# A change to a kernel

A Trainium2 kernel in Tile. Each change is traced through the code before it is run; then its result is given, and at the end why.

## The inputs

From the reference program:

~~~python
kernel_name = 'mk_gnn_resnorm_d1_gnn_r8_d3ed68'
~~~

The reference program's inputs, by name, type and shape:

~~~text
x: float32 [12500, 256]
src: int32 [212500]
dst: int32 [212500]
L0_gnn_W_gc: float32 [256, 256]
L0_gnn_b_gc: float32 [256]
L0_gnn_W_res: float32 [256, 256]
L0_gnn_b_res: float32 [256]
L0_gnn_Wg: float32 [256, 64]
L0_gnn_bg: float32 [64]
L0_gnn_w1: float32 [64, 256, 512]
L0_gnn_b1: float32 [64, 512]
L0_gnn_w2: float32 [64, 512, 256]
L0_gnn_b2: float32 [64, 256]
L0_gnn_gamma: float32 [256]
L0_gnn_beta: float32 [256]
~~~

## The kernel

This version passes the check below. Parts that the changes do not touch are left out, as marked.

~~~python
import heapq
from contextlib import ExitStack
import concourse.bass as bass
import concourse.tile as tile
from concourse import mybir
from concourse._compat import with_exitstack
F32 = mybir.dt.float32
F16 = mybir.dt.float16
BF16 = mybir.dt.bfloat16
I32 = mybir.dt.int32
U32 = mybir.dt.uint32
AF = mybir.ActivationFunctionType
# ... lines 13 to 16 left out
P = 128
N = 12500
D = 256
H = 512
E = 64
CAP = 1024
EPS = 1e-5
M = 212500
NT = (N + P - 1) // P
NP = NT * P
# ... lines 27 to 34 left out
SW = 78
SEG = -(-EC // SW)
RK = 8
GR = 12
# ... lines 39 to 44 left out
MC = UG * GR
SKIP = L - GR * P
BITS = SKIP.bit_length()
LAST = M - HE - (NL - 1) * L
assert LAST <= GR * P
ROWS = MC - (GR - -(-LAST // P))
# ... lines 51 to 53 left out
NPW = 2 * NP // PW
# ... lines 55 to 59 left out
ET = 56
NOWHERE = 2 * NP
# ... lines 62 to 76 left out
TU = 16
TA = 52
NA = TA * P
ZR = NP - NA
TOKENS_A = [
# ... lines 82 to 91 left out
SIZES_B = [TOKENS_B[r] for r in ORDER_B]
MOST_A = TOKENS_A[0] * TU
assert MOST_A <= 4 * P
WIDE = 3
RPE = CAP // P
NSLOT = E * RPE
WROW = 2 * H + 4 * D + 4
OUTSIDE = 1000000.0
GROUPS = [(t, 7) for t in range(0, 91, 7)] + [(91, 6)]
# ... lines 101 to 105 left out
def pieces_of(sizes, most):
    parts = []
    for i, size in enumerate(sizes):
        tiles = -(-size * TU // P)
        k = -(-tiles // most)
        b = 0
        for j in range(k):
            m = (tiles - b + k - j - 1) // (k - j)
            parts.append((i, b, min(m * P, size * TU - b * P)))
            b += m
    return parts
# ... lines 117 to 134 left out
):
    nc = tc.nc
    V, S, T, GP = nc.vector, nc.scalar, nc.tensor, nc.gpsimd
# ... lines 138 to 141 left out
    dram = ctx.enter_context(tc.tile_pool(name="dram", bufs=1, space=DRAM))
    const = ctx.enter_context(tc.tile_pool(name="const", bufs=1))
# ... lines 144 to 146 left out
    xw_d = dram.tile([ZR, DL], F32, name="xw_d")
    oa_d = dram.tile([sum(TOKENS_A) * TU, D], F32, name="oa_d")
    og_d = dram.tile([E * CAP + P, D], F32, name="og_d")
    acc_d = dram.tile([1 + NPW, P, PW], F32, name="acc_d")
    z_d = dram.tile([2 * ZR + E * CAP, D], F32, name="z_d")
# ... lines 152 to 163 left out
    route = ctx.enter_context(tc.tile_pool(name="route", bufs=1))
    total = route.tile([P, E], F32)
    tables = route.tile([P, 2, 2, NSLOT], I32)
    snd = route.tile([P, NSLOT], BF16)
    total_a = route.tile([P, E], F32)
    slot_a = route.tile([P, NSLOT], I32)
# ... lines 170 to 177 left out
    slot, sorted_ = tables[:, 0], tables[:, 1]
    flat = tables.rearrange("p a b c -> p (a b c)")
    accp = ctx.enter_context(tc.tile_pool(name="acc", bufs=1))
    acc = accp.tile([P, 2 * NP], F32)
    acc2 = acc.rearrange("p (h n) -> p h n", h=2)
    xs = acc.rearrange("p (t d) -> p t d", d=D)
    edge_stack = ctx.enter_context(ExitStack())
    edge = edge_stack.enter_context(tc.tile_pool(name="edge", bufs=1))
# ... lines 186 to 199 left out
    def hot(o, v2, n, g, lane_b):
        p = v2.shape[0]
        V.tensor_tensor(
# ... lines 203 to 207 left out
            op=ALU.is_equal,
# ... lines 209 to 222 left out
        of = [(y[s * up : s * up + r, :n], slice(s * n, (s + 1) * n)) for s in range(sides)]
# ... lines 224 to 228 left out
    ps2 = sums.enter_context(tc.tile_pool(name="s_ps2", bufs=2, space=PSUM))
    ps1 = sums.enter_context(tc.tile_pool(name="s_ps1", bufs=1, space=PSUM))
    inner = sums.enter_context(ExitStack())
    one = inner.enter_context(tc.tile_pool(name="s_one", bufs=1))
    hp = inner.enter_context(tc.tile_pool(name="s_hot", bufs=5))
    sp2 = inner.enter_context(tc.tile_pool(name="s_out", bufs=2))
    tab = ps1.tile([P, NSLOT], F32, name="tab")
# ... lines 236 to 246 left out
    line = line_stack.enter_context(tc.tile_pool(name="line", bufs=1))
# ... lines 248 to 256 left out
    def piece(i, n=1):
        return acc[:, i * PW : (i + n) * PW]
# ... lines 259 to 262 left out
    def scrap_of(n):
# ... lines 264 to 266 left out
        assert scrap_at <= MC
        return v
    def scrap_f(n):
# ... lines 270 to 272 left out
        assert scrap_r_at <= MC
# ... lines 274 to 302 left out
    GP.iota(
        lane_b, pattern=[[1, P]], base=0, channel_multiplier=0,
        allow_small_or_imprecise_dtypes=True,
    )
    diff = const.tile([P, P], I32)
    GP.iota(diff, pattern=[[1, P]], base=0, channel_multiplier=-1)
    place = const.tile([P, SW], F32)
    GP.iota(
        place, pattern=[[1, SW]], base=1, channel_multiplier=0,
        allow_small_or_imprecise_dtypes=True,
    )
    part_i = const.tile([P, 1], I32)
    GP.iota(part_i, pattern=[[1, 1]], base=0, channel_multiplier=1)
    slots = const.tile([P, NSLOT], F16)
    GP.iota(
        slots, pattern=[[1, NSLOT]], base=0, channel_multiplier=0,
        allow_small_or_imprecise_dtypes=True,
    )
    a = 0
    for b in sorted(set(TOKENS_A), reverse=True):
        n = TOKENS_A.count(b)
        GP.iota(
            from_a[:, a : a + n], pattern=[[b * TU, n]], base=sum(TOKENS_A[:a]) * TU,
            channel_multiplier=0, allow_small_or_imprecise_dtypes=True,
        )
        a += n
    for k, sizes in enumerate((TOKENS_A, TOKENS_B)):
        for b in set(sizes):
            a, n = sizes.index(b), sizes.count(b)
            GP.memset(room[:, k, a : a + n], float(b * TU))
    GP.iota(cen[:, :HG], pattern=[[H_STEP, HG]], base=0, channel_multiplier=0)
    GP.iota(cen[:, HG:], pattern=[[L_STEP, NL]], base=L_FROM << 8, channel_multiplier=0)
    idents = const.tile([P, 2 * P], F32)
    ident = idents[:, :P]
    V.tensor_scalar(ident, diff, 0.0, None, op0=ALU.is_equal)
    V.tensor_copy(idents[:, P:], ident)
    ident_b = scrap_of(64).bitcast(BF16)
    V.tensor_scalar(ident_b, diff, 0.0, None, op0=ALU.is_equal)
# ... lines 341 to 344 left out
    before = const.tile([P, P], BF16)
    V.tensor_scalar(before, diff, 0.0, None, op0=ALU.is_gt)
# ... lines 347 to 357 left out
    V.tensor_scalar(steps, diff, 1.0, -0.5, op0=ALU.is_equal, op1=ALU.mult)
    V.scalar_tensor_tensor(steps, ident, 0.5, steps, op0=ALU.mult, op1=ALU.add)
    wrap = const.tile([P, P], F32)
    V.tensor_scalar(wrap, diff, float(1 - P), 0.5, op0=ALU.is_equal, op1=ALU.mult)
# ... lines 362 to 364 left out
    GP.memset(zero, 0.0)
# ... lines 366 to 373 left out
    second = [(t, n) for t, n in GROUPS if t >= ET] + [(NT - 1, 1)]
# ... lines 375 to 380 left out
    for k, to in enumerate((src_col, rel)):
# ... lines 382 to 388 left out
    GP.iota(
        place.rearrange("p (s c) -> p s c", c=SW), pattern=[[0, SEG], [1, SW]], base=1,
        channel_multiplier=0, allow_small_or_imprecise_dtypes=True,
# ... lines 392 to 398 left out
    assert len(lent_rows) == EX and EX % RR == 0
# ... lines 400 to 408 left out
    def first_row(c):
        GP.indirect_dma_start(
# ... lines 411 to 433 left out
    V.scalar_tensor_tensor(key, dst_t, float(P), place, op0=ALU.mult, op1=ALU.add)
# ... lines 435 to 437 left out
    V.tensor_tensor(key, key, ends, op=ALU.mult)
# ... lines 439 to 468 left out
    V.tensor_single_scalar(some_i, top_i, 14, op=ALU.arith_shift_right)
# ... lines 470 to 498 left out
    V.tensor_single_scalar(cen, cen, 8, op=ALU.arith_shift_right)
    V.tensor_scalar(lim[:, 0], cen, float(-SL), 0.0, op0=ALU.add, op1=ALU.max)
    V.tensor_scalar_min(lim[:, 0], lim[:, 0], float(N - W))
    V.tensor_scalar(lim[:, 1], cen, float(SL), float(N - W), op0=ALU.add, op1=ALU.min)
# ... lines 503 to 541 left out
    def found(v):
        for j in range(4):
            c = 4 * v + j
            V.scalar_tensor_tensor(
                hit, lane[:, :NT], hi[:, c : c + 1], looked[(v + 1) % 2][:, j],
                op0=ALU.is_equal, op1=ALU.mult, accum_out=fac[:, c : c + 1],
# ... lines 548 to 574 left out
    def check_windows():
        junk = raw[:, 2 * EC + EC // 2 : 2 * EC + EC // 2 + HC]
        for k, (lim_of, op) in enumerate(((0.0, ALU.is_lt), (float(W), ALU.is_ge))):
# ... lines 578 to 599 left out
    def lend(n, dt, of=None):
# ... lines 601 to 604 left out
    o_his = [lend(G * NT // 2, BF16).rearrange("p (k c) -> p k c", c=NT) for _ in range(2)]
    o_los = [lend(GD * P // 2, BF16).rearrange("p (k c) -> p k c", c=P) for _ in range(2)]
    assert spot <= 3 * PW
    l_out = [late[:NL, k * GR * P : (k + 1) * GR * P] for k in range(2)]
    spot = 2 * GR * P
    s_los = [
        lend(GA * P // 2, BF16, late[:EP]).rearrange("p (k c) -> p k c", c=P) for _ in range(2)
    ]
    digs = [lend(CK * G, I32, late[:EP]) for _ in range(2)]
    hi2s = [lend(CK * G, BF16, late[:EP]).rearrange("p (k b) -> p k b", b=2) for _ in range(2)]
    lo2s = [
        lend(CK * GD, BF16, late[:EP]).rearrange("p (k g b) -> p k g b", g=GD, b=2)
        for _ in range(2)
    ]
    nbs = [lend(CK * GA, F32, late[:EP]).rearrange("p (k g) -> p k g", g=GA) for _ in range(2)]
# ... lines 620 to 624 left out
    assert spot <= 4 * PW
# ... lines 626 to 640 left out
    def marking():
        ops = []
        def each(f, a=0):
            for s, e in spans(a):
                ops.append(lambda s=s, e=e: f(s, e))
# ... lines 646 to 652 left out
        ops.append(first)
        ops.append(lambda: V.tensor_scalar(
            at_w, l_dst, n0_lane[:NL], 255.0, op0=ALU.subtract, op1=ALU.min
        ))
        each(lambda a, b: V.tensor_tensor(
            is_self[:, a:b], l_src[:, a:b], l_dst[:, a:b], op=ALU.is_equal
        ))
        each(lambda a, b: V.tensor_tensor(
            again[:, a:b], l_dst[:, a:b], l_dst[:, a - 1 : b - 1], op=ALU.is_equal
# ... lines 662 to 665 left out
        ops.append(lambda: V.scalar_tensor_tensor(
# ... lines 667 to 669 left out
        for i, (lim_of, op) in enumerate(((0.0, ALU.is_lt), (float(W), ALU.is_ge))):
            ops.append(lambda i=i, lim_of=lim_of, op=op: V.tensor_scalar(
# ... lines 672 to 680 left out
        def fit():
            V.tensor_scalar(
                fits[:, 1:2], fit_p, float(LAST - L), 0.0, op0=ALU.add, op1=ALU.is_gt
# ... lines 684 to 686 left out
        ops.append(fitting)
        ops.append(lambda: V.memset(is_self, 1.0))
        ops.append(lambda: V.tensor_tensor_scan(
            before_, is_self, left[:, :L], 0.0, op0=ALU.mult, op1=ALU.add
        ))
        ops.append(fit)
# ... lines 693 to 696 left out
        each(lambda a, b: V.scalar_tensor_tensor(
            l_buf[:, a:b], left[:, a + 1 : b + 1], float(MARK), at_w[:, a:b],
            op0=ALU.mult, op1=ALU.add,
        ))
        each(lambda a, b: V.scalar_tensor_tensor(
            l_w[:, a:b], l_w[:, a:b], float(2 * MARK), l_buf[:, a:b],
            op0=ALU.mult, op1=ALU.add,
        ))
        ops.append(lambda: V.tensor_scalar_min(l_b, before_, float(SKIP)))
# ... lines 706 to 709 left out
        ops.append(lambda: V.tensor_scalar_add(l_b, left[:, :L], -1.0))
# ... lines 711 to 715 left out
        by = 1 << bit
# ... lines 717 to 732 left out
    def lag_at(t):
        return min(LAG if t < CA else LAG_B, max(1, (ROWS - 10 - t) // 12))
    def at_row(c, f):
        heapq.heappush(todo, (c, len(given_at), f))
        given_at.append(c)
# ... lines 738 to 740 left out
    def take(name, t, f):
        queue[name].append(f)
        if len(queue[name]) == 1:
            later(t, f)
    def give(name, t, k=0.5):
        queue[name].pop(0)
# ... lines 747 to 755 left out
    turning, to_turn = [0], []
    def hold(t, f):
        to_turn.append(f)
        next_turn(t)
    def next_turn(t):
        while to_turn and turning[0] < 2:
            turning[0] += 1
            to_turn.pop(0)(t)
# ... lines 764 to 770 left out
    def one_hot(c):
        assert c < laid_to[0]
# ... lines 773 to 775 left out
        if c < NE:
            o_last[u] = V.tensor_scalar(
                o_of[u][:, j], lane, rel[:, c : c + 1], fac[:, c : c + 1],
                op0=ALU.is_equal, op1=ALU.mult,
            )
        else:
            o_last[u] = V.tensor_scalar(
                o_of[u][:, j], lane, rel[:, c : c + 1], None,
                op0=ALU.is_equal, op1=ALU.add, accum_out=o_sum[:, c % 16 : c % 16 + 1],
            )
    def row(c):
        g, j = divmod(c, GR)
        last = j == GR - 1 or c == ROWS - 1
        u, k = divmod(c, RR)
        h_row, turn_of = place_of(c)
        if c >= EA + EX:
            i = GP.indirect_dma_start(
# ... lines 793 to 797 left out
            if k == 0 and turn_of in row_last:
                sync(i, row_last.pop(turn_of))
# ... lines 800 to 809 left out
        if m == 0:
            sync(i, o_last.pop(v))
        if m == OR - 1:
            del o_of[v]
# ... lines 814 to 818 left out
    def own(g):
        if g < HG:
            return
        if (g - HG) % 4 == 0:
            n = min(4, UG - g)
            own_begins["from"] = g
            _, own_begins["n0"] = nc.values_load_multi_w_load_instructions(
# ... lines 826 to 833 left out
    def out_of(g, n, t):
# ... lines 835 to 837 left out
        p = p_of.pop(g)
# ... lines 839 to 844 left out
    def add_own(g, s, p, t):
        V.scalar_tensor_tensor(
            s[:, :D], own_of.pop(g), s[:, D:], p[:, :D], op0=ALU.mult, op1=ALU.add
# ... lines 848 to 855 left out
    begun, added, started, nodes_go = [0], [0], [-100], [False]
    BETWEEN = 12
    def to_nodes(g, q, t):
        if g % 4 == 0:
            n = min(4, UG - g)
            _, r = nc.values_load_multi_w_load_instructions(
# ... lines 862 to 878 left out
    def begin_nodes(t):
        ready = NT if added[0] == UG else first_node(added[0]) // P
        while begun[0] < NT:
            n = 2
            if begun[0] + n > ready:
                break
            between = max(6, min(BETWEEN, 2 * lag_at(t) + 2))
            at = max(t, started[0] + (3 * BETWEEN + 4 if begun[0] == TA else between))
            started[0] = at
            if at > t:
                at_row(at, lambda t, t0=begun[0], n=n: nodes(t0, n, t))
            else:
                nodes(begun[0], n, t)
            begun[0] += n
    xts = {}
    def fetch(t0):
# ... lines 895 to 897 left out
        xt = xts[t0] = two.tile([P, 2, DL], F32, name="xt", bufs=3)
        if t0 < TA:
            xt, of = xt[:, :, :D], x[t0 * P : t0 * P + (n - 1) * P + r]
        else:
            assert t0 in made and (t0 < NT - 2 or NT - 1 in made)
            of = xw_d[t0 * P - NA : t0 * P - NA + (n - 1) * P + r]
        S.dma_start(xt[:r, :n], of.rearrange("(t p) d -> p t d", p=r))
    made = set()
# ... lines 906 to 942 left out
    def nodes(t0, n, t):
        r = rows(t0)
        fetch(t0 + n)
        xt = xts.pop(t0)
        early = t0 < TA
        v = {}
        def of(name, shape, dt=F32, bufs=None):
            v[name] = two.tile(shape, dt, name=name, bufs=bufs or 3)
# ... lines 951 to 966 left out
        def turned(t):
            q = v.pop("q").rearrange("p (i k n) -> p i k n", i=2, k=2)
            S.copy(of("xT", [P, 2, 2, P], bufs=2)[:, :n, :, :r], q[:, :n, :, :r])
# ... lines 970 to 1005 left out
        def best(t):
# ... lines 1007 to 1024 left out
            for j in range(n):
                V.tensor_scalar(
                    o1[:r, j], lane_b[:r, :E], ix[:r, j, 0:1], None, op0=ALU.is_equal
                )
                V.scalar_tensor_tensor(
                    both[:r, j], lane_b[:r, :E], ix[:r, j, 1:2], o1[:r, j],
                    op0=ALU.is_equal, op1=ALU.add,
# ... lines 1032 to 1065 left out
        def ranks(t):
            for i in range(n):
# ... lines 1068 to 1072 left out
                for k in range(2):
                    V.scalar_tensor_tensor(
                        junk[:r], lane[:r, :E], v["ix"][:r, i, k : k + 1], ahead[:r],
                        op0=ALU.is_equal, op1=ALU.mult, accum_out=v["rk"][:r, i, k : k + 1],
# ... lines 1077 to 1084 left out
        def codes(t):
# ... lines 1086 to 1091 left out
            V.scalar_tensor_tensor(
                of("lo", [P, 2, 2])[:r, :n], blk[:r, :n], float(-P), rk[:r, :n],
# ... lines 1094 to 1096 left out
            V.tensor_scalar(
                code[:r, :n], blk[:r, :n], float(RPE), OUTSIDE, op0=ALU.is_ge, op1=ALU.mult
            )
            V.tensor_add(code[:r, :n], code[:r, :n], blk[:r, :n])
            V.scalar_tensor_tensor(
                code[:r, :n], ix[:r, :n], float(RPE), code[:r, :n], op0=ALU.mult, op1=ALU.add
# ... lines 1103 to 1109 left out
        def entries(i, k, t):
            at = two.tile([P, NSLOT], BF16, name="at", bufs=4)
            V.tensor_scalar(
                at[:r], slots[:r], v["code"][:r, i, k : k + 1], None, op0=ALU.is_equal
            )
            lo = v["lo"][:r, i, k : k + 1]
            vals = two.tile([P, 2, P], BF16, name="vals", bufs=4)
            V.tensor_scalar(
                vals[:r, 0], lane_b[:r], lo, float(P * (1 + t0 + i + k * NT)),
                op0=ALU.is_equal, op1=ALU.mult,
            )
            V.tensor_scalar(
                vals[:r, 1], lane_b[:r], lo, part[:r], op0=ALU.is_equal, op1=ALU.mult
            )
            later(t, lambda t: enter(i, k, at, vals, t))
        def enter(i, k, at, vals, t):
            for m in range(2):
                T.matmul(
                    tab, vals[:r, m], at[:r],
                    start=t0 + i in (0, TA) and k + m == 0,
                    stop=t0 + i in (TA - 1, NT - 1) and k + m == 2,
                )
            if t0 + i == TA - 1 and k == 1:
                at_row(t + 2, pass_a)
        (scale if early else begin)(t)
    at = 0
    def strip(n, k=1, dt=F32):
        nonlocal at
        v = []
        for _ in range(k):
            if at < NA < at + n:
                at = NP
            v.append((acc[:, at : at + n]).bitcast(dt))
            at += n
        assert at <= NP + NA
        return v
    h1_a = strip(4 * MOST_A, 2)
    xT_a = strip(2 * MOST_A, 2)
    (base_a,), (ix_at,), b1_a = strip(E), strip(8), strip(4, 2)
    w1_a, xg_a = strip(2 * H), strip(D2)
    w1_a, w2_a = w1_a + strip(2 * H), strip(4 * D, 2)
    bb_a = strip(D, 2)
    yo_a = strip(D, 3)
    (found_a,) = strip(8 * E)
    xg_a += strip(D2, 6)
    ix_at = ix_at.rearrange("p (k t) -> p k t", k=2)
# ... lines 1156 to 1162 stand in the diff
    def order_b():
        spot = 0
        def one(shape):
            nonlocal spot
            v = found_a[: shape[0], spot : spot + shape[1]]
            spot += shape[1]
            return v
        ord_p = hp_a[:1, : 2 * E].rearrange("p (k e) -> p k e", k=2)
        order_of(one, total, room[:, 1], ord_p, exp_b, over_b, True)
        V.tensor_add(over_n, over_a, over_b)
    def order_of(one, total, room, ord_p, exp, over, by_turns=False):
        junk, cnt, pos, perm = one([E, E]), one([E, 1]), one([E, 2]), one([E, E])
        V.scalar_tensor_tensor(
            junk, total[:E], 1.0, ident[:E, :E], op0=ALU.mult, op1=ALU.mult, accum_out=cnt
        )
        V.tensor_scalar(
            junk, total[:E], cnt, None, op0=ALU.is_gt, op1=ALU.add, accum_out=pos[:, 0:1]
        )
        V.scalar_tensor_tensor(
            junk, total[:E], cnt, below[:E], op0=ALU.is_equal, op1=ALU.mult,
            accum_out=pos[:, 1:2],
        )
        V.tensor_add(pos[:, 0:1], pos[:, 0:1], pos[:, 1:2])
        V.tensor_scalar(perm, lane[:E, :E], pos[:, 0:1], None, op0=ALU.is_equal)
        V.tensor_copy(pos[:, 0:1], part[:E])
        V.tensor_scalar_min(pos[:, 1:2], cnt, float(CAP))
        for k in range(2):
            T.matmul(ord_p[:, k], pos[:, k : k + 1], perm, start=True, stop=True)
        first, to = ord_p[:, 0], [exp[:, k] for k in range(2)]
        if by_turns:
            first = first.rearrange("p (h e) -> p e h", h=2)
            to = [v.rearrange("p (e h) -> p e h", h=2) for v in to]
        V.tensor_copy(to[0], first)
        V.tensor_scalar_mul(to[1], first, float(RPE))
        more = one([1, E])
# ... lines 1198 to 1205 stand in the diff
        V.tensor_scalar(slot_a, node, float(-P), 0.0, op0=ALU.add, op1=ALU.max)
        V.memset(dense_a, 0)
        spot = 0
        def one(shape):
            nonlocal spot
            v = w1_a[1][: shape[0], spot : spot + shape[1]]
            spot += shape[1]
            return v
        junk, cnt, perm = order_of(
            one, total_a, room[:, 0], hp_a[:1, : 2 * E].rearrange("p (k e) -> p k e", k=2),
            exp_a, over_a,
        )
        V.scalar_tensor_tensor(
            junk, perm, 1.0, from_a, op0=ALU.mult, op1=ALU.mult, accum_out=cnt
        )
        V.tensor_scalar_mul(junk, ident[:E, :E], cnt)
        base_p = hp_a[:, 2 * E : 3 * E]
        T.matmul(base_p, ones_f[:E], junk, start=True, stop=True)
        V.tensor_copy(base_a, base_p)
        def look_up(a):
            for k in range(2):
                for i in range(4):
                    V.scalar_tensor_tensor(
                        found_a[:, (4 * k + i) * E : (4 * k + i + 1) * E], lane[:, :E],
                        ix_a[:, k, a + i : a + i + 1], base_a,
                        op0=ALU.is_equal, op1=ALU.mult, accum_out=ix_at[:, k, i : i + 1],
                    )
            V.tensor_tensor(ix_at, ix_at, rk_a[:, :, a : a + 4], op=ALU.add)
            V.tensor_scalar_min(
                pos_a[:, :, a : a + 4], ix_at, float(sum(TOKENS_A) * TU - 1)
            )
        for a in range(0, TA, 4):
            at_row(t + 60 + 2 * a, lambda t, a=a: look_up(a))
        shares = [
            (8 * max(0.386, 0.001667 * m), 2.0 * -(-m // P)) for _, _, m in parts_a
        ]
        cost = [a + b for a, b in zip(
            [h for h, _ in shares] + [0.0], [0.0] + [o for _, o in shares]
        )]
        first = t + 34
        step = (END_A - 20 - first) / sum(cost)
        regs, done = {}, set()
        begins_at = []
        c = first
        for v in cost:
            begins_at.append(c)
            c += v * step
        begins_at.append(c)
# ... lines 1254 to 1256 left out
        def columns(q):
            i, b, m = parts_a[q]
            if i % 4 == 0:
                _, regs["sp", i // 4] = nc.values_load_multi_w_load_instructions(
# ... lines 1261 to 1272 left out
            if rest >= up:
                moves.append((0, up, 0, full + 1))
                if rest > up:
                    moves.append((up, rest, full, 1))
            else:
                if full:
                    moves.append((0, up, 0, full))
                if rest:
                    moves.append((0, rest, full, 1))
            if at and full:
                moves.append((up, P, 0, full))
            for p0, p1, k, n in moves:
                to, c = (p0 + at, g + k) if p0 < up else (p0 - up, g + k + 1)
                nc.sync.dma_start(
                    dense_a[to : to + p1 - p0, c : c + n],
                    slot_a[p0:p1, bass.ds(e * RPE + k, n)],
                )
        def weights(i):
            e = regs["sp", i // 4][i % 4]
            assert i < 2 or ("hidden", i - 2) in done
# ... lines 1293 to 1296 left out
        def weights_b(i):
            e = regs["sp", i // 4][i % 4]
            assert i < 2 or ("stored", i - 2) in done
# ... lines 1300 to 1313 left out
        def bring_rows(*q):
            to_bring.extend(q)
            while to_bring and len({*xg_at, *gathers_of(to_bring[0])}) <= len(xg_a):
                fetch_rows(to_bring.pop(0))
        def fetch_rows(q):
            for c in gathers_of(q):
                if c < turns[0]:
                    continue
                assert c == turns[0]
                g = xg_a[c % len(xg_a)]
                assert all(g is not v for v in xg_at.values())
                turns[0] += 1
                GP.indirect_dma_start(
# ... lines 1327 to 1332 left out
        def turn_rows(q, k0, t):
# ... lines 1334 to 1339 left out
            while a < to:
# ... lines 1341 to 1343 left out
                for c in range(2):
                    if p0:
                        assert w == 0
# ... lines 1347 to 1356 left out
            if to == end:
                for k in [k for k in xg_at if (k + 1) * P <= end]:
                    xg_at.pop(k)
                bring_rows()
            at_row(t + 3, lambda t: turned_rows(q, k0, w, by, t))
        def turned_rows(q, k0, w, by, t):
            assert q < 2 or ("hidden", q - 2, 3) in done
# ... lines 1364 to 1371 left out
        def hidden_a(q, j, t):
            i, b, m = parts_a[q]
            per = at_once(m)
            assert ("turned", q) in done and ("weights", i) in done
            assert all(k == q and l // per == j // per for k, l in hp_of)
            at = j % per * (4 * P // per)
# ... lines 1378 to 1386 left out
        def gelu_a(q, j):
            i, b, m = parts_a[q]
            assert q < 2 or ("last", q - 2) in done
            h1 = h1_a[q % 2].rearrange("p (j n) -> p j n", j=4)
            if j == 3 and (b * P + m) == TOKENS_A[i] * TU:
                done.add(("hidden", i))
            S.activation(
                h1[:, j, :m], hp_of.pop((q, j)), AF.Gelu, bias=b1_a[i % 2][:, j : j + 1]
            )
        outs = [0]
        def product_a(q, k, n, t):
            i, b, m = parts_a[q]
            w2 = w2_a[i % 2].rearrange("p (c d) -> p c d", d=D)
            h1 = h1_a[q % 2].rearrange("p (j n) -> p j n", j=4)
# ... lines 1401 to 1403 left out
            assert ("hidden", q, 3) in done and (q, 3) not in hp_of and ("weights_b", i) in done
# ... lines 1405 to 1417 left out
        for q, (i, b, m) in enumerate(parts_a):
# ... lines 1419 to 1436 left out
            per = at_once(m)
            for j in range(4):
                a = c + (hidden_to - c) * (j - j % per) / 4
# ... lines 1440 to 1494 left out
        to = by_group((src_col, rel)[which][:, HC:])[:, :, j : j + 4].rearrange("p g a -> p a g")
# ... lines 1496 to 1506 left out
    def marks(i):
# ... lines 1508 to 1513 left out
        V.scalar_tensor_tensor(
            rel[:, c : c + n], mark[:, i : i + n], float(-MARK), rel[:, c : c + n],
# ... lines 1516 to 1524 left out
        V.tensor_single_scalar(dig, s, 7, op=ALU.arith_shift_right)
# ... lines 1526 to 1563 left out
    def counted_c():
        V.tensor_scalar_max(d_out, deg, 1.0)
        V.tensor_sub(s_sb, d_out, d_in)
        V.tensor_single_scalar(s_sb, s_sb, 0.0, op=ALU.is_equal)
# ... lines 1568 to 1574 left out
    def counted_e():
        V.tensor_scalar_add(bad_n, bad_p, float(LAST - L))
        V.tensor_scalar(unfit_i, bad_p, float(LAST - L), 0.0, op0=ALU.add, op1=ALU.is_gt)
# ... lines 1578 to 1590 left out
    for i, (t0, n) in enumerate(second):
# ... lines 1592 to 1635 left out
        at = [(0, CA + 8), (0.24, CA + 96), (0.36, CA + 232), (1, 955)]
        for (a, r), (b, to) in zip(at, at[1:]):
# ... lines 1638 to 1643 left out
    def go(c0, c1):
# ... lines 1645 to 1651 left out
        for c in range(c0, c1):
            row(c)
            if c + MARKS < ROWS:
# ... lines 1655 to 1657 left out
            while todo and todo[0][0] <= c:
                heapq.heappop(todo)[2](c)
        while todo:
            t, _, f = heapq.heappop(todo)
# ... lines 1662 to 1667 left out
    with tc.If(unfit > 0), ExitStack() as stack:
        two = stack.enter_context(tc.tile_pool(name="g_two", bufs=2))
        a, b, r_o = (two.tile([P, NT], F32, name=n, bufs=1) for n in ("w_a", "w_b", "w_o"))
        weight(r_o, d_out, a, b)
        with tc.For_i(0, NT - 1, 1) as t:
            v = two.tile([P, D], F32, name="r_c")
# ... lines 1674 to 1676 left out
        v = two.tile([P, D], F32, name="r_c")
# ... lines 1678 to 1680 left out
        V.memset(acc, 0.0)
        V.memset(d_in, 0.0)
        def everywhere(e, n):
            s_c = two.tile([P, 1], I32, name="s_c")
            d_i = two.tile([P, 1], I32, name="d_i")
# ... lines 1686 to 1691 left out
            d_c = two.tile([P, 1], F32, name="d_c")
            V.tensor_copy(d_c, d_i)
            r_c = two.tile([P, D], F32, name="r_c")
            GP.indirect_dma_start(
# ... lines 1696 to 1700 left out
            with tc.For_i(0, NT, 1) as t:
                o_c = two.tile([P, P], F32, name="o_c")
                V.tensor_scalar(o_c, lane, d_c, None, op0=ALU.is_equal)
                V.tensor_scalar_add(d_c, d_c, float(-P))
# ... lines 1705 to 1721 left out
        nc.sync.dma_start(
            acc_d[1:].rearrange("a p f -> p a f"), acc.rearrange("p (a f) -> p a f", f=PW)
        )
    nodes_stack = sums.enter_context(ExitStack())
    two = nodes_stack.enter_context(tc.tile_pool(name="s_two", bufs=2))
    gps = [b[:, :DL] for b in banks]
    began_a = [False]
    pps = banks[0][:, DL : DL + 3 * E].rearrange("p (k e) -> p k e", e=E)
    def cleared(pieces):
        for i in pieces:
            _, u = nc.values_load_multi_w_load_instructions(
                unfit_i[0:1, 0:1],
                engines=[SP],
                min_val=0,
                max_val=1,
                skip_runtime_bounds_check_because="unfit_i is a comparison",
            )
            nc.sync.dma_start(
                piece(i), acc_d[bass.ds(u[0] * (i + 1), 1)].rearrange("a p f -> p (a f)")
            )
    with tc.manual_schedule(engines=EVERY):
        fetch(0)
        for i in range(4):
            at_row(
                CA + 4 + 20 * i if i < 3 else make_at(1) + 40,
                lambda t, i=i: cleared([3 + i, NPW - 4 + i]),
            )
        of = [*range(TA, NT - 2, 2), NT - 2, NT - 1]
        for i, t0 in enumerate(of):
            at_row(make_at(i / len(of)), lambda t, t0=t0: make(t0, t))
        nodes_go[0] = True
        begin_nodes(CA)
        go(CA, ROWS)
    nodes_stack.close()
# ... lines 1756 to 1774 stand in the diff
    V.tensor_single_scalar(second, held, P * (NT + 1) - 0.5, op=ALU.is_gt)
    V.scalar_tensor_tensor(node, second, float(-NP), held, op0=ALU.mult, op1=ALU.add)
# ... lines 1777 to 1785 stand in the diff
        wp = stack.enter_context(tc.tile_pool(name="w", bufs=3, reuse_waits="tile"))
        one = stack.enter_context(tc.tile_pool(name="x_one", bufs=1, reuse_waits="tile"))
        two = stack.enter_context(tc.tile_pool(name="x_two", bufs=2, reuse_waits="tile"))
        ps1 = stack.enter_context(tc.tile_pool(name="x_ps1", bufs=1, space=PSUM))
        ps2 = stack.enter_context(tc.tile_pool(name="x_ps2", bufs=2, space=PSUM))
        REGS = 4
        def load(e):
            of_e = wpack[bass.ds(e, 1)].rearrange("a p f -> p (a f)")
            w1 = wp.tile([P, 2 * H], F32, name="w1")
            nc.sync.dma_start(w1, of_e[:, : 2 * H])
            b1 = wp.tile([P, 4], F32, name="b1")
            nc.sync.dma_start(b1, of_e[:, 2 * H + 4 * D :])
            return w1, b1
        def load_b(e):
            of_e = wpack[bass.ds(e, 1)].rearrange("a p f -> p (a f)")
            w2 = wp.tile([P, 4 * D], F32, name="w2")
            nc.sync.dma_start(w2, of_e[:, 2 * H : 2 * H + 4 * D])
            bb = wp.tile([P, D], F32, name="bb")
            nc.sync.dma_start(bb, b2[bass.ds(e, 1)].to_broadcast([P, D]))
            return w2, bb
        def gather(at, n, of=xb_d):
            xg = []
            for k in range(n):
                g = two.tile([P, D2], F32, name="xg", bufs=13)
                GP.indirect_dma_start(
                    out=g,
                    out_offset=None,
                    in_=of,
                    in_offset=bass.IndirectOffsetOnAxis(ap=at[:, k : k + 1], axis=0),
                )
                xg.append(g)
            return xg
        def turn(xg):
# ... lines 1819 to 1825 left out
            xT = two.tile([P, 2, WIDE * P], F32, name="xT")
            V.tensor_copy(xT[:, :, : n * P], xtp[:, :, : n * P])
            return xT
        def hidden(w1, b1, xT, m):
            w1 = w1.rearrange("p (c h) -> p c h", h=H)
            h1 = two.tile([P, 4, WIDE * P], F32, name="h1")
            per = 4 if m <= P else 2 if m <= 2 * P else 1
            for j0 in range(0, 4, per):
                if j0 == 2:
                    yield h1
                hp = ps2.tile([P, 4 * P], F32, name="hp", bufs=3)
                of = {
                    j: hp[:, (j - j0) * (4 * P // per) :][:, :m] for j in range(j0, j0 + per)
# ... lines 1839 to 1848 left out
        def gates_of(xg, second):
            gate = two.tile([P, 4], F32, name="gate", bufs=4)
            for k, g in enumerate(xg):
                V.scalar_tensor_tensor(
                    gate[:, k : k + 1], second[:, k : k + 1], g[:, D + 1 :], g[:, D : D + 1],
                    op0=ALU.mult, op1=ALU.add,
                )
            return gate
        def products(w2, bb, h1, m):
            w2 = w2.rearrange("p (c d) -> p c d", d=D)
            for k in range(-(-m // P)):
                r = min(P, m - k * P)
                yp = ps2.tile([P, D], F32, name="yp")
                ends = second_products(yp, h1[:, :, k * P : k * P + r], w2, r)
                yo = two.tile([P, D], F32, name="yo", bufs=6)
                for y, c in ends:
                    V.tensor_add(yo[:r, c], y, bb[:r, c])
                yield k, r, yo
        def outputs(w2, bb, at, gate, h1, m, between=None):
            for k, r, yo in products(w2, bb, h1, m):
                if k and between:
                    between()
                V.tensor_scalar_mul(yo[:r], yo[:r], gate[:r, k : k + 1])
                st = GP.indirect_dma_start(
                    out=z_d,
                    out_offset=bass.IndirectOffsetOnAxis(ap=at[:r, k : k + 1], axis=0),
                    in_=yo[:r],
                    in_offset=None,
                )
                tc.declare_no_dep(st.ins, group="z", reason="a row of its own for each output")
                tc.add_to_no_dep_group("z", st.ins)
                yield
        def brought(u):
            y = two.tile([P, 4, D2], F32, name="cy")
            nc.sync.dma_start(
                y, xa_d[bass.ds(u * 4 * P, 4 * P)].rearrange("(t p) d -> p t d", p=P)
# ... lines 1885 to 1891 stand in the diff
                in_=of,
                in_offset=bass.IndirectOffsetOnAxis(ap=at[:, k, i : i + 1], axis=0),
            )
            return o
        def add(y, o, i, k):
            V.scalar_tensor_tensor(
                y[:, i, :D], o, y[:, i, D + k : D + k + 1], y[:, i, :D],
                op0=ALU.mult, op1=ALU.add,
            )
        def turned_nodes(y, u, h):
            q = ps1.tile([P, 4 * P], F32, name="cq")
            for i in range(4):
                T.transpose(q[:, i * P : (i + 1) * P], y[:, i, h * P : (h + 1) * P], ident)
            to = acc2[:, h, bass.ds(u * 4 * P, 4 * P)]
            yield
            S.copy(to, q)
            yield
            V.bn_stats(stat[:, h, bass.ds(u, 1)].rearrange("p a b -> p (a b)"), to)
            yield
        parts = pieces_of(SIZES_B, WIDE)
        AHEAD = 3
        xg, given, given_b, regs, gate = {}, {}, {}, {}, {}
        snd_sorted = one.tile([P, NSLOT], F32)
        def columns_of(i):
            _, regs["dve", i // REGS] = nc.values_load_multi_w_load_instructions(
                exp_b[0:1, 1, i : i + REGS],
                engines=[DVE],
                min_val=0,
                max_val=(E - 1) * RPE,
                skip_runtime_bounds_check_because="exp_b is an order of the experts",
            )
        def weights_of(q):
            if q >= len(parts) or parts[q][1]:
                return
            i = parts[q][0]
            if i % REGS == 0:
                _, regs["sp", i // REGS] = nc.values_load_multi_w_load_instructions(
# ... lines 1929 to 1933 left out
                )
            given[i] = load(regs["sp", i // REGS][i % REGS])
        def second_of(q):
            if q < len(parts) and not parts[q][1]:
                i = parts[q][0]
                given_b[i] = load_b(regs["sp", i // REGS][i % REGS])
        def table(q, k):
            i, b, m = parts[q]
            return sorted_[:, k, i * RPE + b : i * RPE + b + 4]
        def rows_of(q):
            i, b, m = parts[q]
            if b == 0:
                if i % REGS == 0:
                    columns_of(i)
                c = regs["dve", i // REGS][i % REGS]
                V.tensor_copy(
                    sorted_[:, 0, i * RPE : (i + 1) * RPE], slot[:, 0, bass.ds(c, RPE)]
                )
            xg[q] = []
            return [
                lambda k=k: xg[q].extend(gather(table(q, 0)[:, k : k + 1], 1))
                for k in range(-(-m // P))
            ]
        def ends_of(q):
            i, b, m = parts[q]
            if b == 0:
                c = regs["dve", i // REGS][i % REGS]
                V.tensor_copy(
                    sorted_[:, 1, i * RPE : (i + 1) * RPE], slot[:, 1, bass.ds(c, RPE)]
                )
                V.tensor_copy(snd_sorted[:, i * RPE : (i + 1) * RPE], snd[:, bass.ds(c, RPE)])
        def turned(q):
# ... lines 1966 to 1988 stand in the diff
                if next(v, 0) == 0:
                    in_turn.remove(v)
        gathers = []
        def next_gather():
            if gathers:
                gathers.pop(0)()
            else:
# ... lines 1996 to 2001 stand in the diff
        for q in range(AHEAD):
            for f in rows_of(q):
                f()
        slots_b()
        for q in range(AHEAD):
            ends_of(q)
        xT = turned(0)
# ... lines 2009 to 2015 stand in the diff
                halves = hidden(*given[i], xT, m)
                h1 = next(halves)
            add_next(landed)
# ... lines 2019 to 2025 stand in the diff
            if q + 1 < len(parts):
                xT = turned(q + 1)
            for k in range(n_last // 2):
                next(last)
            if more:
                next(halves, None)
                next_steps()
            for k in range(n_last // 2, n_last):
                next(last)
            weights_of(q + AHEAD)
            if q:
                second_of(q + AHEAD - 1)
# ... lines 2038 to 2052 stand in the diff
        phase.__exit__(None, None, None)
        with tc.If(nc.values_load(over_n[0:1, 0:1]) > 0):
            with tc.For_i(0, E, 1) as e:
                w1, w2 = load(e), load_b(e)
                at = two.tile([P, RPE], I32, name="at")
                V.tensor_copy(at, slot_a[:, bass.ds(e * RPE, RPE)])
                for b in range(0, RPE, 2):
                    *_, h1 = hidden(*w1, turn(gather(at[:, b : b + 2], 2, xa_d)), 2 * P)
                    for k, r, yo in products(*w2, h1, 2 * P):
                        nc.sync.dma_start(og_d[bass.ds(e * CAP + (b + k) * P, P)], yo)
            none = two.tile([P, D], F32, name="yo", bufs=6)
            V.memset(none, 0.0)
            nc.sync.dma_start(og_d[E * CAP :], none)
            late_a = one.tile([P, 2, TA], F32)
            V.tensor_scalar(
                late_a, rk_a, CAP - 0.5, float(E * CAP), op0=ALU.is_gt, op1=ALU.mult
            )
            V.scalar_tensor_tensor(late_a, ix_a, float(CAP), late_a, op0=ALU.mult, op1=ALU.add)
            V.tensor_tensor(late_a, late_a, rk_a, op=ALU.add)
            V.tensor_scalar(pos_a, late_a, float(E * CAP), None, op0=ALU.min)
            with tc.For_i(0, UNITS, 1) as u:
                y = brought(u)
                at = two.tile([P, 2, 4], I32, name="at3")
                V.tensor_copy(at, pos_a[:, :, bass.ds(u * 4, 4)])
                for i in range(4):
                    for k in range(2):
                        add(y, bring(at, i, k, og_d), i, k)
                for h in range(2):
                    for _ in turned_nodes(y, u, h):
                        pass
            for a in range(2 * (NT - TA)):
                nc.sync.dma_start(z_d[a * P : (a + 1) * P], none)
            with tc.For_i(0, E, 1) as e:
                w1, w2 = load(e), load_b(e)
                at = two.tile([P, 2, RPE], I32, name="at2")
                V.tensor_copy(at, slot[:, :, bass.ds(e * RPE, RPE)])
                second = two.tile([P, RPE], F32, name="second")
                V.tensor_copy(second, snd[:, bass.ds(e * RPE, RPE)])
                for b in range(0, RPE, 2):
                    g = gather(at[:, 0, b : b + 2], 2)
                    gb = gates_of(g, second[:, b : b + 2])
                    *_, h1 = hidden(*w1, turn(g), 2 * P)
                    for _ in outputs(*w2, at[:, 1, b : b + 2], gb, h1, 2 * P):
                        pass
    with ExitStack() as stack:
        one = stack.enter_context(tc.tile_pool(name="f_one", bufs=1, reuse_waits="tile"))
        two = stack.enter_context(tc.tile_pool(name="f_two", bufs=2, reuse_waits="tile"))
        xq = stack.enter_context(tc.tile_pool(name="f_x", bufs=6, reuse_waits="tile"))
        zq_stack = stack.enter_context(ExitStack())
        zq = zq_stack.enter_context(tc.tile_pool(name="f_z", bufs=4, reuse_waits="tile"))
        ps1 = stack.enter_context(tc.tile_pool(name="f_ps1", bufs=1, space=PSUM))
        ps2 = stack.enter_context(tc.tile_pool(name="f_ps2", bufs=5, space=PSUM))
# ... lines 2105 to 2108 left out
        z4 = z_d[: 2 * ZR].rearrange("(k t p) d -> p k t d", p=P, k=2)
# ... lines 2110 to 2153 left out
        xq_b = stack.enter_context(tc.tile_pool(name="f_xb", bufs=4, reuse_waits="tile"))
# ... lines 2155 to 2173 left out
        base = one.tile([P, 2], F32)
        V.tensor_mul(base, mean, amp)
        V.tensor_sub(base, bet, base)
        d_amp = one.tile([P, 2, P], F32)
        d_base = one.tile([P, 2, P], F32)
        for h in range(2):
            V.tensor_scalar_mul(d_amp[:, h], ident, amp[:, h : h + 1])
            V.tensor_scalar_mul(d_base[:, h], ident, base[:, h : h + 1])
        for g, units in enumerate(sets):
            st = two.tile([P, 16, 6], F32, name="st")
            if g == 1:
                V.memset(st, 0.0)
            m, gap, ve, less, rs, q_ = (
                two.tile([P, 16], F32, name=name)
                for name in ("m", "gap", "ve", "less", "rs", "rsq")
            )
            V_ = GP if g < len(sets) - 2 else V
            at = 0
            for u in units:
# ... lines 2193 to 2197 left out
                for h in range(2 * by_act):
                    y = acc2[:, h, t0 * P : (t0 + n - 1) * P + r]
                    if u in (1, 3, 5):
                        GP.tensor_scalar(
                            y, y, amp[:, h : h + 1], base[:, h : h + 1],
# ... lines 2203 to 2205 left out
                    S.activation(
                        y, y, AF.Identity, bias=base[:, h : h + 1], scale=amp[:, h : h + 1]
# ... lines 2208 to 2238 left out
                if squared:
                    V.tensor_scalar_mul(m[:, of], m[:, of], -1.0 / D)
                    for i in range(n):
                        S.activation(
                            two.tile([P, D], F32, name="junk"), z[:, i], AF.Square,
# ... lines 2244 to 2266 left out
            for u in units:
# ... lines 2268 to 2270 left out
                for i in range(n):
                    if u % 2 == 0 and n == 8:
                        GP.tensor_scalar(
# ... lines 2274 to 2322 left out
~~~

## The check

Each version is built for the chip and then run in the instruction-level simulator with its race detector on. The run must end, and the outputs must be finite and agree with the reference within bounds. A version can fail by a data race, a semaphore race, a deadlock, NaN or inf, wrong values, a read of memory that it has not written, or a refusal by the build. The simulator fills memory that was never written with NaN and refuses most reads of bytes that still belong to an earlier tile. Tile gives a tile its slot at its first write; tiles of one tag take their slots in the order in which the code first writes them, while other ready work may be reordered; a deadlock over slots is found when the kernel is built.

## Change 1, to the kernel above

~~~diff
--- before.py
+++ after.py
@@ -1156,7 +1156,11 @@
     ROWS_A = sum(TOKENS_A) * TU
     dense_a = flat[:, 3 * D : 3 * D + -(-ROWS_A // P)]
     parts_a = [(i, 0, n * TU) for i, n in enumerate(TOKENS_A)]
-    END_A = ROWS + 20
+    END_A = ROWS + 4
+    early_co = [
+        acc[:, a + i * D : a + (i + 1) * D]
+        for a, n in ((NP, 16), (8 * MOST_A, 12)) for i in range(n)
+    ]
     exp_b = route.tile([1, 2, E], I32)
     over_b = route.tile([1, 1], F32)
     over_n = route.tile([1, 1], I32)
@@ -1198,8 +1202,17 @@
         V.tensor_tensor(more, ord_p[:, 1], room, op=ALU.is_gt)
         V.tensor_reduce(over, more, axis=AX.X, op=ALU.add)
         return junk, cnt, perm
+    rank_b, to_b = (sorted_[:, k].bitcast(F32) for k in range(2))
     def pass_a(t):
         began_a[0] = True
+        GP.iota(
+            rank_b, pattern=[[0, E], [P, RPE]], base=0, channel_multiplier=1,
+            allow_small_or_imprecise_dtypes=True,
+        )
+        GP.iota(
+            to_b, pattern=[[CAP, E], [P, RPE]], base=2 * ZR, channel_multiplier=1,
+            allow_small_or_imprecise_dtypes=True,
+        )
         second, node = (v[:, :NSLOT] for v in xT_a)
         V.tensor_single_scalar(second, tab, P * (NT + 1) - 0.5, op=ALU.is_gt)
         V.scalar_tensor_tensor(node, second, float(-NP), tab, op0=ALU.mult, op1=ALU.add)
@@ -1756,19 +1769,9 @@
     inner.close()
     phase = tc.manual_schedule(engines=EVERY)
     phase.__enter__()
-    held, second, node, rank, to = (
-        v[:, k * NSLOT : (k + 1) * NSLOT] for v, n in ((h1_a[0], 3), (h1_a[1], 2)) for k in range(n)
-    )
-    GP.iota(
-        rank, pattern=[[0, E], [P, RPE]], base=0, channel_multiplier=1,
-        allow_small_or_imprecise_dtypes=True,
-    )
-    GP.iota(
-        to, pattern=[[CAP, E], [P, RPE]], base=2 * ZR, channel_multiplier=1,
-        allow_small_or_imprecise_dtypes=True,
-    )
+    held, second, node = (h1_a[0][:, k * NSLOT : (k + 1) * NSLOT] for k in range(3))
     V.tensor_tensor(
-        held.rearrange("p (e b) -> p e b", b=RPE), rank.rearrange("p (e b) -> p e b", b=RPE),
+        held.rearrange("p (e b) -> p e b", b=RPE), rank_b.rearrange("p (e b) -> p e b", b=RPE),
         total_a[:, :, None].to_broadcast([P, E, RPE]), op=ALU.add,
     )
     V.scalar_tensor_tensor(held, held, CAP - 0.5, tab, op0=ALU.is_lt, op1=ALU.mult)
@@ -1777,9 +1780,9 @@
     V.tensor_scalar(slot[:, 0], node, float(-P - NA), 0.0, op0=ALU.add, op1=ALU.max)
     def slots_b():
         V.tensor_copy(snd, second)
-        V.scalar_tensor_tensor(to, held, 0.0, to, op0=ALU.is_equal, op1=ALU.mult)
-        V.scalar_tensor_tensor(to, second, float(ZR), to, op0=ALU.mult, op1=ALU.add)
-        V.tensor_tensor(slot[:, 1], to, slot[:, 0], op=ALU.add)
+        V.scalar_tensor_tensor(to_b, held, 0.0, to_b, op0=ALU.is_equal, op1=ALU.mult)
+        V.scalar_tensor_tensor(to_b, second, float(ZR), to_b, op0=ALU.mult, op1=ALU.add)
+        V.tensor_tensor(slot[:, 1], to_b, slot[:, 0], op=ALU.add)
     sums.close()
     edge_stack.close()
     with ExitStack() as stack:
@@ -1885,7 +1888,7 @@
             )
             return y
         def bring(at, i, k, of=oa_d):
-            o = two.tile([P, D], F32, name="co", bufs=6)
+            o = early_co.pop(0) if early_co else two.tile([P, D], F32, name="co", bufs=6)
             GP.indirect_dma_start(
                 out=o,
                 out_offset=None,
@@ -1966,23 +1969,36 @@
             i, b, m = parts[q]
             gate[q] = gates_of(xg[q], snd_sorted[:, i * RPE + b : i * RPE + b + 4])
             return turn(xg.pop(q))
-        AT_ONCE = 4
+        AT_ONCE, BY_PART = len(early_co), 3
         nodes_a = [(t, k) for t in range(TA) for k in range(2)]
-        per = (len(nodes_a) - AT_ONCE) / (len(parts) - 5)
+        first_co = AT_ONCE // BY_PART
+        per = (len(nodes_a) - AT_ONCE) / (len(parts) - 5 - first_co)
+        def begun_by(q):
+            return max(0, int((q - first_co) * per))
         ys, brought_, to_turn = {}, [], []
         def bring_next():
             t, k = nodes_a.pop(0)
             u, i = divmod(t, 4)
-            if u not in ys:
-                ys[u] = brought(u)
             o = bring(pos_a[:, :, u * 4 : u * 4 + 4], i, k)
             brought_.append((o, u, i, k))
+        def bring_nodes():
+            for _, u, _, _ in brought_[: BY_PART + 2]:
+                if u not in ys and (u < 2 or (u - 2, 1) in went):
+                    ys[u] = brought(u)
         def add_next(n):
-            for o, u, i, k in brought_[:n]:
+            for _ in range(n):
+                if brought_[0][1] not in ys:
+                    return
+                o, u, i, k = brought_.pop(0)
                 add(ys[u], o, i, k)
                 if (i, k) == (3, 1):
                     to_turn.extend([(u, 0), (u, 1)])
-            del brought_[:n]
+        went = set()
+        def turn_next():
+            u, h = to_turn.pop(0)
+            went.add((u, h))
+            in_turn.append(turned_nodes(ys[u], u, h))
+            next(in_turn[-1])
         in_turn = []
         def next_steps():
             for v in in_turn[:]:
@@ -1996,6 +2012,7 @@
                 GP.memset(one.tile([1, 1], F32, name="between"), 0.0)
         for _ in range(AT_ONCE):
             bring_next()
+        bring_nodes()
         for q in range(AHEAD):
             weights_of(q)
             second_of(q)
@@ -2009,7 +2026,7 @@
         begun, last = 0, None
         for q in range(len(parts) + 1):
             more = q < len(parts)
-            landed = max(0, len(brought_) - begun)
+            landed = min(BY_PART, len(brought_) - begun)
             n_last = -(-parts[q - 1][2] // P) if q else 0
             if more:
                 i, b, m = parts[q]
@@ -2019,7 +2036,7 @@
             if q + AHEAD < len(parts):
                 gathers += rows_of(q + AHEAD)
                 ends_of(q + AHEAD)
-            begun = min(len(nodes_a), int((q + 1) * per) - int(q * per)) * more
+            begun = min(len(nodes_a), begun_by(q + 1) - begun_by(q)) * more
             gathers += [bring_next] * begun
             for _ in range(max(1, len(gathers) + 1 - n_last)):
                 next_gather()
@@ -2038,15 +2055,13 @@
             if more:
                 last = outputs(*given_b[i], table(q, 1), gate.pop(q), h1, m, next_gather)
             if to_turn:
-                u, h = to_turn.pop(0)
-                in_turn.append(turned_nodes(ys[u], u, h))
-                next(in_turn[-1])
+                turn_next()
+            bring_nodes()
         add_next(len(brought_))
-        assert not nodes_a
+        assert not nodes_a and not brought_
         next_steps()
-        for u, h in to_turn:
-            in_turn.append(turned_nodes(ys[u], u, h))
-            next(in_turn[-1])
+        while to_turn:
+            turn_next()
             next_steps()
         next_steps()
         next_steps()
~~~

### Trace

1. The hunks in order.
 - `END_A` becomes `ROWS + 4`. `early_co` lists 28 views of `acc`, each [P, 256] F32: 16 from column `NP`, 12 from column `8 * MOST_A`.
 - `rank_b, to_b` are F32 views of the two halves of `sorted_`; `pass_a` fills them by `GP.iota`.
 - The old `rank`, `to` and their iotas go; `held, second, node` lie in `h1_a[0]`.
 - `slots_b` uses `to_b`.
 - `bring` pops from `early_co` before it falls back on tag `co`.
 - `AT_ONCE` is 28, `BY_PART` 3; `begun_by`, `bring_nodes`, `went` and `turn_next` are added; `add_next` can return early.
 - The part loop and its tail use them.

2. `early_co` bounds. NP = 98·128 = 12544, NA = 6656. The first run is columns 12544 to 16640, inside `2 * NP` = 25088. The passing code cut three 512-column pieces from `h1_a[0]`, whose width is `4 * MOST_A`, so MOST_A ≥ 384; the assert gives MOST_A ≤ 512. The second run starts between 3072 and 4096 and ends between 6144 and 7168. It stays below NA if MOST_A ≤ 448. The value of `TOKENS_A` is left out. Above that it would touch columns NA to NP, which `strip` skips. In the phase printed after `go`, nothing shown reads those columns, but the last section reads them through `acc2`, so the question stays open. The two runs cannot overlap.

3. Does either run hit something live? Strip order is `h1_a` (0 to 8·MOST_A), `xT_a`, `base_a`, `ix_at`, `b1_a`, then weights with `xg_a[0]` between them, `bb_a`, `yo_a`, `found_a` and the other six of `xg_a`. `held, second, node` take 0 to 1536, below the second run. For MOST_A = 384, w1_a[1] jumps to NP, so `found_a` is at NP + 1024 + 2048 + 512 + 768 = NP + 4352, past the first run's end NP + 4096. For 448, `xg_a[0]` and `w1_a[1]` are both above NP and `found_a` lies later still. For 512, both `w1_a` blocks lie above NP, and `found_a` lies later again. So `order_b`'s scratch is outside. `yo_a` and weights are overlaid, but these are views of the one tile `acc`, and Tile's tracked access history orders a gather behind earlier readers of the same bytes.

4. Is an early piece overwritten before its add? `turned_nodes` writes `acc2[:, h, bass.ds(u * 4 * P, 4 * P)]`. With h = 1, unit u covers pieces 2u and 2u+1. Unit 0 turns after eight adds, so pieces 0 to 7 are spent and 0, 1 are overwritten. Unit 1 turns after 16 adds and overwrites 2, 3. Units 2 to 7 overwrite pieces already spent. With h = 0, the second run starts at column 3072 or more, thus u ≥ 6, which turns after 56 adds; pieces 16 to 27 are add 28 at the latest. With u = 0 to 2 and h = 0 the bytes of `held` and `second` go, and `slots_b()` runs before the loop. Closed.

5. `rank_b` and `to_b`. `sorted_ = tables[:, 1]` is flat columns 1024 to 2047. `dense_a` begins at 768; ROWS_A/128 is at least about 104, and it would need more than 256 columns (over 32768 rows) to reach 1024. MOST_A times 64 cannot exceed 32768, so it never does. `V.memset(dense_a, 0)` and the DMAs into `dense_a` therefore leave the iotas alone. Are there other writers of `flat` between `pass_a` and the phase? Lines such as 170 to 177 and 1440 to 1494 are left out, so this cannot be read; no printed line writes there.

6. The iota operands: output F32 [P, 512] in SBUF on GpSimd, same patterns as before, largest value 11776 + 63·1024 + 1023, below 2^24. The I32 tile is read through the F32 bitcast only. First reader: `rank_b.rearrange` in `held`, after `pass_a`. Then `rows_of` overwrites `sorted_[:, 0]`, in program order after `held`; it does not touch `sorted_[:, 1]`. `slots_b()` stands after the three `rows_of` and before `ends_of`, which is the first writer of `sorted_[:, 1]`. `to_b` is thus intact when `slot[:, 1]` is formed. Closed by that placement.

7. The first trips of the part loop. Before it, 28 brings run, and `bring_nodes()` sees entries 0 to 4, all u = 0, so `ys[0]`. q = 0: landed = min(3, 28) adds 0 to 2. q = 1: adds 3 to 5; the window 6 to 10 holds u = 1, so `ys[1]`. q = 2: adds 6 to 8, unit 0 complete, turn (0,0). q = 3: adds 9 to 11, turn (0,1), then window 12 to 16 includes u = 2 and (0,1) is in `went`, so `ys[2]`. Entry 16 is added at q = 5. Unit 1 completes at q = 5, turns at 5 and 6; the window after q = 6 is 21 to 25, so `ys[3]`, used at q = 8. No early return leaves an add stranded.

8. Tag `cy` has two bufs. `ys[u]` is written only after `(u - 2, 1)` is in `went`, and `turn_next` runs the generator to its first `yield`, past all four transposes, the last reads of `y`. So the slot's last reader precedes the write in the code. The SP queue then waits only on earlier-written PE work, whose weights were loaded earlier on SP. No cycle.

9. Tag `co` has six bufs. `first_co` = 28 // 3 = 9. The count of parts is not shown, but 64 experts give at least 64 if every size is nonzero, so `per` ≤ 76/50 = 1.52 and `begun` ≤ 2. A bring in trip q is added in trip q + 2, since `landed` excludes the previous `begun`. Live pool tiles at most 4. At q = 8 entries 24 to 26 are added; entry 27 follows at q = 9. Up to 28 outstanding gathers earlier use private bytes, so no slot is demanded.

10. The end. `begun_by(len - 5)` is 76 or, by rounding, 75. In the second case the next trip's difference is capped by `len(nodes_a)` to the one left. Last adds fall at trip len − 4 or len − 3, and the last two turns no later than len − 2. Does the single-buffered `cq` then meet a transpose whose predecessor's `S.copy` is unwritten? Every trip with `more` calls `next_steps()` before the turn, and trip len has nothing to turn. The tail loop alternates `turn_next` and `next_steps`. The asserts on `nodes_a` and `brought_` hold. `add_next(0)` does not index an empty list.

11. `bring` in the overflow branch: 28 pops have emptied `early_co`, so it uses `co`. `AT_ONCE` is taken before any pop. The first gathers depend on the `oa_d` stores, as before; a DMA's completion semaphore orders them, which the Trainium skill's page "DMA: Bandwidth & Descriptors" requires and Tile generates. Pending descriptors, 28·128 row reads, are not measured against a stated count limit, but the carveout of 16 KiB per partition over 16 partitions holds 16384 of 16 bytes.

12. `END_A` shrinks the span for pass A by 16 rows, so `step` falls a little. The asserts in `gelu_a`, `turned_rows` and `hidden_a` test order against fixed offsets such as `at_row(t + 3, ...)`. The row counts that decide are left out; the reduction is small against several hundred rows. This is a residual build risk only.

13. Weighing. No printed line shows a fault. The riskiest new access is the early gathers over `acc`, closed by step 4: each unit's turn overwrites only pieces already added. Unseen are other uses of `flat` beyond column 1024 and the row counts that decide the asserts on pass A's timing. The forecast is a pass.

Verdict before the run: it passes the check (chance of passing: 80 in 100).

### Result

The version passed the check. It also gave the right result on a Trainium2 chip.

## Why change 1 passed

A near version deadlocked:

~~~text
DeadlockException: Deadlock detected!
Tile cy_22643 (needed by I-22644, InstDMACopy from kernel.py::1886) is waiting for a slot of tag 'cy' (without tag= or offset=, a tile's tag is its name) of pool 'x_two' (bufs=2); all of that tag's slots are held by cy_22591, cy_22617.
If the tiles on a line above must be live at the same time, raise bufs= for their tag or give some of them another tag.
  line 2325, in kernel: with tile.TileContext(nc) as tc:
~~~

From that version to this one:

~~~diff
--- before.py
+++ after.py
@@ -1980,14 +1980,24 @@
             t, k = nodes_a.pop(0)
             u, i = divmod(t, 4)
-            if u not in ys:
-                ys[u] = brought(u)
             o = bring(pos_a[:, :, u * 4 : u * 4 + 4], i, k)
             brought_.append((o, u, i, k))
+        def bring_nodes():
+            for _, u, _, _ in brought_[: BY_PART + 2]:
+                if u not in ys and (u < 2 or (u - 2, 1) in went):
+                    ys[u] = brought(u)
         def add_next(n):
-            for o, u, i, k in brought_[:n]:
+            for _ in range(n):
+                if brought_[0][1] not in ys:
+                    return
+                o, u, i, k = brought_.pop(0)
                 add(ys[u], o, i, k)
                 if (i, k) == (3, 1):
                     to_turn.extend([(u, 0), (u, 1)])
-            del brought_[:n]
+        went = set()
+        def turn_next():
+            u, h = to_turn.pop(0)
+            went.add((u, h))
+            in_turn.append(turned_nodes(ys[u], u, h))
+            next(in_turn[-1])
         in_turn = []
         def next_steps():
@@ -2003,4 +2013,5 @@
         for _ in range(AT_ONCE):
             bring_next()
+        bring_nodes()
         for q in range(AHEAD):
             weights_of(q)
@@ -2045,13 +2056,11 @@
                 last = outputs(*given_b[i], table(q, 1), gate.pop(q), h1, m, next_gather)
             if to_turn:
-                u, h = to_turn.pop(0)
-                in_turn.append(turned_nodes(ys[u], u, h))
-                next(in_turn[-1])
+                turn_next()
+            bring_nodes()
         add_next(len(brought_))
-        assert not nodes_a
+        assert not nodes_a and not brought_
         next_steps()
-        for u, h in to_turn:
-            in_turn.append(turned_nodes(ys[u], u, h))
-            next(in_turn[-1])
+        while to_turn:
+            turn_next()
             next_steps()
         next_steps()
~~~

The place most easily broken is tag `cy`. `brought` fills it from pool `x_two` with two slots, while 28 prefetches now run before the first `add`. In (t, k) order eight entries make a unit, so those 28 entries span units 0 to 3.

The near version kept `ys[u] = brought(u)` inside `bring_next`. The prefetch loop therefore wrote a third `cy` tile, at the seventeenth entry, before any add or transpose of unit 0 or 1. The message says so: `cy_22643` waits for a slot, and `cy_22591` and `cy_22617` hold both. They are likely units 2, 0 and 1; the message does not name units. The readers that would free a slot stand later in the ordered schedule, behind matmuls whose weights SP loads only after that write, so the build finds a cycle.

Here `bring_next` only gathers. `bring_nodes` writes `ys[u]` under `u < 2 or (u - 2, 1) in went`. `turn_next` adds to `went` and runs the generator past its four transposes, the last reads of that `y`. Each third or later tile thus follows its slot's last reader in the code. `add_next` returns if the unit is missing. The deciding rule, that all slots of a tag held means waiting, comes from the message and the code's `bufs=2`.

The trace in hindsight. The forecast was right. Step 8 decided it: the `went` condition and the transposes before the first `yield`. Step 7's trips recount correctly: `ys[1]` after q = 1, `ys[2]` after q = 3, `ys[3]` after q = 6. Step 13 ranked the `acc` pieces as riskiest; step 4's arithmetic for them holds.

Step 6 is false in "The I32 tile is read through the F32 bitcast only": `table` later hands `sorted_` as I32 to the gathers and scatters, after `rows_of` and `ends_of` overwrite it. The same step calls `ends_of` "the first writer of `sorted_[:, 1]`"; the iota in `pass_a` and `slots_b()` itself write those bytes earlier through `to_b`, so `ends_of` is only the first to overwrite them after `slots_b()`, which is what its conclusion needs.

Steps 2, 5 and 12 rested on left-out lines (`TOKENS_A`, other uses of `flat`, the row counts that decide pass A's asserts), and step 9 assumed 64 parts or more. The clean build settles the asserts; the passing run shows no conflict on `flat`.

To carry over. When prefetches are issued further ahead in a manual schedule, check each tile the prefetch helper writes as a side effect: with `bufs=2`, the third tile's first write must follow the code's last read of the first or the second, if those reads need work that the writing engine issues behind that write.
